# Prologue synchronisation of the masked graph attention kernel: buffers shared between the normalised rows and the attention pipeline

A Trainium2 kernel in raw Bass, reviewed for correctness before it was run.

## The reference

~~~python
import numpy as np
import jax
import jax.numpy as jnp
def _softmax(x, axis=-1):
    return jax.nn.softmax(x, axis=axis)
def _gelu(x):
    return jax.nn.gelu(x, approximate=True)
def _silu(x):
    return jax.nn.silu(x)
def _sigmoid(x):
    return jax.nn.sigmoid(x)
def _layernorm(x, axis=-1, eps=1e-5):
    m = jnp.mean(x, axis=axis, keepdims=True)
    v = jnp.var(x, axis=axis, keepdims=True)
    return (x - m) / jnp.sqrt(v + eps)
def _scatter_add(tgt, idx, src, axis=0):
    return tgt.at[idx].add(src)
def _segment_sum(src, seg, n):
    return jax.ops.segment_sum(src, seg, n)
kernel_name = 'mk_adj_preln_d1_adj_256_915fe2'
def setup_inputs(seed: int = 0):
    np.random.seed(seed)
    _w = jnp.asarray
    def _rec_inputs():
        import jax
        import jax.numpy as jnp
        _gk = jax.random.key(seed)
        x = -0.0005207 + 1.001 * jax.random.normal(jax.random.fold_in(_gk, 1), (8192, 256), jnp.float32)
        _w = (1.0 + jnp.arange(8192, dtype=jnp.float32)) ** -0.5
        _w = _w / _w.mean()
        _pij = jnp.clip(0.00195312 * _w[:, None] * _w[None, :], 0.0, 1.0)
        _a = jax.random.uniform(jax.random.fold_in(_gk, 2), (8192, 8192)) < _pij
        adj = _a.astype(jnp.int32)
        return x, adj
    x, adj = _rec_inputs()
    def _L0_gnn_setup():
        import jax, jax.numpy as jnp
        import numpy as np
        N, D = (8192, 256)
        NEG_BIG = -9000000000000000.0
        key = jax.random.key(seed)
        k1, k2, k3 = jax.random.split(key, 3)
        h = jax.random.normal(k1, (N, D), dtype=jnp.float32)
        adj = jax.random.randint(k2, (N, N), 0, 2, dtype=jnp.int32)
        bound = np.sqrt(6.0 / (2 * D + 1)).astype(np.float32)
        a = jax.random.uniform(k3, (2 * D, 1), dtype=jnp.float32, minval=-bound, maxval=bound)
        return {'h': h, 'adj': adj, 'a': a}
    _L0_gnn_all = _L0_gnn_setup()
    _L0_gnn_in = {k: v for k, v in _L0_gnn_all.items() if k in ('a', )}
    del _L0_gnn_all
    return {
        "x": x,
        "adj": adj,
        "L0_gnn_a": _L0_gnn_in["a"],
    }
def reference(x, adj, L0_gnn_a):
    import jax
    import jax.numpy as jnp
    def _L0_gnn_ref(h, adj, a):
        import jax, jax.numpy as jnp
        import numpy as np
        N, D = (8192, 256)
        NEG_BIG = -9000000000000000.0
        d = h.shape[1]
        h1 = h @ a[:d]
        h2 = h @ a[d:]
        e = jax.nn.leaky_relu(h1 + h2.T, negative_slope=0.01)
        attention = jnp.where(adj > 0, e, NEG_BIG)
        attention = jax.nn.softmax(attention, axis=1)
        return attention @ h
    h = jnp.maximum(_layernorm(x, axis=-1), 0.0)
    x = x + _L0_gnn_ref(h, adj, L0_gnn_a)
    return x
_drawn_inputs = setup_inputs
def setup_inputs(seed=0):
    import zlib
    import numpy as np
    out = dict(_drawn_inputs(seed))
    spreads = {}
    factors = {}
    for name, (base, spread) in spreads.items():
        noise = np.random.default_rng([zlib.crc32(name.encode()), seed]).standard_normal(out[name].shape)
        drawn = base * np.exp(spread * noise) if base else spread * noise
        out[name] = jnp.asarray(drawn.astype(out[name].dtype))
    for name, factor in factors.items():
        out[name] = (out[name] * factor).astype(out[name].dtype)
    return out
~~~

## The kernel before

This version failed with a data race:

~~~text
RaceCondition: Single-core race (core 0)
WRITE(E) without proper synchronization with prior op READ(E) which is DVE instruction #43, but this WRITE is only synchronized with DVE instructions through #41.
Prior Instruction I-1371 : DVE TensorScalarPtr out=[dt.float32r@h_lo_set+1032:[[16512, 128], [1, 256]]] in=[dt.float32@E_set+1024:[[2048, 128], [1, 256]], dt.float32@d_now_set:[[4, 128], [1, 1]], dt.float32@h_hi_set+1032:[[16512, 128], [1, 256]]] op0=AluOpType.mult reverse0=False op1=AluOpType.subtract reverse1=False apply_transpose=False is_tensor_scalar_addr=False is_scalar_tensor_tensor=True is_tensor_tensor_scan=False negate_second_output=False 
Current Instruction I-1375 : DVE TensorScalarPtr out=[dt.float32@E_set+1024:[[2048, 128], [1, 512]]] in=[dt.float32@r_rep_set:[[1024, 128], [1, 512]], dt.float32@q_all_set+2:[[64, 128], [1, 1]], dt.float32@floor_set:[[1, 128], [1, 1]]] op0=AluOpType.mult reverse0=False op1=AluOpType.max reverse1=False apply_transpose=False is_tensor_scalar_addr=False is_scalar_tensor_tensor=False is_tensor_tensor_scan=False negate_second_output=False 
~~~

~~~python
import concourse.bass as bass
from concourse import mybir
from contextlib import ExitStack
def masked_graph_attention(nc, x, adj, a, out):
    f32, f32r, i32, i8 = mybir.dt.float32, mybir.dt.float32r, mybir.dt.int32, mybir.dt.int8
    f8 = mybir.dt.float8e5
    ALU = mybir.AluOpType
    ACT = mybir.ActivationFunctionType
    ds = bass.ds
    P = 128
    N, D = x.shape
    G = 4
    BLK = P * G
    NB = N // BLK
    NI = NB // 2
    NT = N // P
    CI, PI = 2, 4
    CB, PB = CI * NI, PI * NI
    NTOT = NB * NI
    PAIR = 2 * BLK
    WC = D + 2
    HL, LL = 4, 2
    PS = 320
    ENDING = {0: [0, 1], 1: [2], 2: [3], 3: []}
    EPS = 1e-5
    SLOPE = 0.01
    HEADROOM = 35.0
    x_v = x.rearrange("(c p e) d -> c p (e d)", p=P, e=G)
    x_w = x.rearrange("(c p e) d -> c p e d", p=P, e=G)
    out_v = out.rearrange("(c p e) d -> c p (e d)", p=P, e=G)
    adj_v = adj.rearrange("(b p t) j -> b p t j", p=P, t=G)
    a_row = a.rearrange("k o -> o k")
    ctx = ExitStack()
    with ctx:
        def sb(name, shape, dt):
            return ctx.enter_context(nc.sbuf_tensor(name, shape, dt))
        def pb(name, shape, dt):
            return ctx.enter_context(nc.psum_tensor(name, shape, dt))
        def sem(name):
            return ctx.enter_context(nc.semaphore(name))
        h_hi = sb("h_hi", [P, NT, WC], f32r)
        h_lo = sb("h_lo", [P, NT, WC], f32r)
        adj_in = sb("adj_in", [P, CI, G, BLK], i32)
        mask8 = sb("mask8", [P, CI, G, BLK], f8)
        mask_words = mask8[:, :, :, :].rearrange("p c t j -> p (c t j)").bitcast(f32).rearrange(
            "p (c t w) -> p c t w", c=CI, t=G)
        E = sb("E", [P, 2, PAIR], f32)
        W = sb("W", [P, 2, PAIR], f32)
        w_hi = sb("w_hi", [P, HL, PAIR], f32r)
        w_lo = sb("w_lo", [P, LL, PAIR], f32r)
        r_rep = sb("r_rep", [P, 2, BLK], f32)
        ident = sb("ident", [P, P], f32)
        ones = sb("ones", [P, P], f32)
        a_rep = r_rep[:, 1, 0:2 * D]
        xb = sb("xb", [P, G, D], f32)
        hb = sb("hb", [P, G, D], f32)
        x_bufs = {1: W[:, 0, :].rearrange("p (e d) -> p e d", e=G)}
        h_bufs = {1: E[:, 1, :].rearrange("p (e d) -> p e d", e=G)}
        hmean, hshare = hb[:, 0, :], hb[:, 1, :]
        rb_later = hb[:, 2:4, :].rearrange("p a (u i) -> p (a u) i", i=P)
        rb_first = W[:, 1, 0:BLK].rearrange("p (t i) -> p t i", t=G)
        stage = sb("stage", [P, G, WC], f32)
        r_all = sb("r_all", [P, NT], f32)
        q_all = sb("q_all", [P, NT], f32)
        bst = sb("bst", [P, G, 6], f32)
        mv = sb("mv", [P, G, 2], f32)
        rstd = sb("rstd", [P, G], f32)
        nmean = sb("nmean", [P, G], f32)
        shift = sb("shift", [P, G], f32)
        zeros = sb("zeros", [P, G], f32)
        mhalf = sb("mhalf", [P, G], f32)
        h12 = sb("h12", [P, 2, G], f32)
        anorm = sb("anorm", [P, 2], f32)
        nshift = sb("nshift", [P, 2], f32)
        nsum = sb("nsum", [P, 1], f32)
        floor = sb("floor", [P, 1], f32)
        eps = sb("eps", [P, G], f32)
        d_now = sb("d_now", [P, G], f32)
        half = sb("half", [P, 2], f32)
        zrow = sb("zrow", [P, G], f32)
        den = sb("den", [P, G], f32)
        rinv = sb("rinv", [P, G], f32)
        acc = pb("acc", [P, G, 512], f32)
        T = pb("T", [P, CI, BLK], f32)
        T8 = T[:, :, :].rearrange("p c w -> p (c w)").bitcast(i8).rearrange("p (c i e) -> p c e i", c=CI, e=G)
        rep = pb("rep", [P, BLK], f32)
        hs_ps = pb("hs_ps", [P, 512], f32)
        junk = rep[:, :].rearrange("p (u d) -> p u d", u=2)
        s_a = sem("a_loaded")
        s_adj = [sem(f"adj_loaded{i}") for i in range(CI)]
        s_x = sem("x_loaded")
        s_x1 = sem("x1_loaded")
        s_const = sem("constants_ready")
        s_pool = sem("pool_step")
        s_mask = sem("mask_ready")
        s_gate = sem("convert_gate")
        s_vgate = sem("aggregate_gate")
        s_T = sem("mask_transposed")
        s_e = sem("e_ready")
        s_w = sem("w_ready")
        s_hi = sem("hi_ready")
        s_lo = sem("lo_ready")
        s_lop = sem("lo_pool_ready")
        s_used = sem("pair_used")
        s_acc = sem("acc_done")
        s_free = sem("acc_evacuated")
        s_den = sem("den_step")
        s_rinv = sem("rinv_ready")
        s_fin = sem("finish_step")
        s_y = sem("rows_normalised")
        s_o = sem("out_ready")
        s_stored = sem("x_buffer_free")
        s_rb = sem("rb_ready")
        s_rep = sem("rep_ready")
        s_rr = sem("r_rep_ready")
        s_bn = sem("bn_done")
        s_st = sem("stats_ready")
        s_rs = sem("rstd_ready")
        s_z = sem("normed")
        s_dot = sem("row_sums_done")
        s_ex = sem("exps_ready")
        s_hsum = sem("h_summed")
        s_hh = sem("h_hi_ready")
        s_hl = sem("h_lo_ready")
        s_ns = sem("nshift_ready")
        s_fl = sem("floor_ready")
        s_hs = sem("hsum_ready")
        block = ctx.enter_context(nc.Block())
        def run(eng, iteration):
            def one(b, first_block, last_block):
                iteration(b, 0, first_block, last_block, True, False)
                with eng.Fori(1, NI - 1) as it:
                    iteration(b, it, first_block, last_block, False, False)
                iteration(b, NI - 1, first_block, last_block, False, True)
            one(0, True, False)
            with eng.Fori(1, NB - 1) as b:
                one(b, False, False)
            one(NB - 1, False, True)
        @block.sync
        def _(sp):
            def load_x(c):
                if isinstance(c, int):
                    if c >= 2:
                        sp.wait_ge(s_z, 1 if c == 2 else c)
                    sp.dma_start(x_bufs.get(c, xb[:, :, :]), x_w[c]).then_inc(s_x1 if c == 1 else s_x, 16)
                else:
                    sp.wait_ge(s_z, c)
                    sp.dma_start(xb[:, :, :], x_w[c]).then_inc(s_x, 16)
            def load_adj(b, it, kc, wait):
                n = b * NI + it
                if wait:
                    sp.wait_ge(s_mask, n * CI + kc - 1)
                sp.dma_start(adj_in[:, kc, :, :], adj_v[b, :, :, ds((it * CI + kc) * BLK, BLK)]).then_inc(
                    s_adj[kc], 16)
            def iteration(b, it, first_block, last_block, first, last):
                for kc in range(CI):
                    if first_block:
                        c = it * CI + kc
                        load_x(c)
                        if first and kc == 0:
                            sp.dma_start(a_rep, a_row.partition_broadcast(P)).then_inc(s_a, 16)
                    load_adj(b, it, kc, not (first_block and first))
                if last and first_block:
                    sp.wait_ge(s_z, NB)
                    sp.sem_inc(s_stored, 16)
            run(sp, iteration)
            sp.wait_ge(s_stored, 16 * (NB + 1))
        @block.gpsimd
        def _(pool):
            nc.gpsimd.memset(ident[:], 0.0).then_inc(s_pool, 1)
            nc.gpsimd.memset(ones[:], 1.0)
            nc.gpsimd.memset(mhalf[:], -0.5)
            nc.gpsimd.memset(half[:], 0.5)
            nc.gpsimd.memset(eps[:], EPS)
            nc.gpsimd.memset(zeros[:], 0.0)
            nc.gpsimd.memset(h_hi[:, :, D + 1:WC].bitcast(f32), 0.0)
            nc.gpsimd.memset(h_lo[:, :, D + 1:WC].bitcast(f32), 0.0)
            pool.wait_ge(s_pool, 1)
            nc.gpsimd.affine_select(out=ident[:], in_=ident[:], compare_op=ALU.not_equal, fill=1.0, base=0,
                                    pattern=[[-1, P]], channel_multiplier=1).then_inc(s_const, 1)
            pool.wait_ge(s_const, 1)
            pool.wait_ge(s_dot, 2)
            nc.gpsimd.tensor_tensor(nshift[:], anorm[:], half[:], ALU.pow).then_inc(s_pool, 1)
            pool.wait_ge(s_pool, 2)
            nc.gpsimd.tensor_scalar(anorm[:], nshift[:], -(1.0 - SLOPE) * float(D) ** 0.5, HEADROOM,
                                    ALU.mult, ALU.add).then_inc(s_pool, 1)
            pool.wait_ge(s_pool, 3)
            nc.gpsimd.tensor_scalar(nshift[:], anorm[:], 0.0, None, ALU.min).then_inc(s_pool, 1)
            pool.wait_ge(s_pool, 4)
            nc.gpsimd.tensor_tensor(nsum[:], nshift[:, 0:1], nshift[:, 1:2], ALU.add).then_inc(s_ns, 1)
            def norm(c):
                pool.wait_ge(s_st, c + 1)
                if not isinstance(c, int) or c > 0:
                    pool.wait_ge(s_z, c)
                nc.gpsimd.tensor_tensor(rstd[:], mv[:, :, 1], eps[:], ALU.add).then_inc(s_pool, 1)
                nc.gpsimd.tensor_tensor(nmean[:], zeros[:], mv[:, :, 0], ALU.subtract)
                pool.wait_ge(s_pool, 2 * c + 5)
                nc.gpsimd.tensor_tensor(rstd[:], rstd[:], mhalf[:], ALU.pow).then_inc(s_pool, 1)
                pool.wait_ge(s_pool, 2 * c + 6)
                nc.gpsimd.tensor_tensor(shift[:], nmean[:], rstd[:], ALU.mult).then_inc(s_rs, 1)
            def spread_r(b):
                if isinstance(b, int) and b == 0:
                    pool.wait_ge(s_ex, 1)
                else:
                    if isinstance(b, int) and b == 1:
                        pool.wait_ge(s_hl, NB)
                    pool.wait_ge(s_rep, b)
                pool.wait_ge(s_const, 1)
                rb = rb_first if isinstance(b, int) and b == 0 else rb_later
                nc.gpsimd.tensor_copy(rb, r_all[:, ds(G * b, G)].unsqueeze(2).to_broadcast([P, G, P])
                                      ).then_inc(s_rb, 1)
            def subtract(g, k, early):
                pool.wait_ge(s_hi, g + 1)
                if not early:
                    pool.wait_ge(s_used, g + 1 - LL)
                nc.gpsimd.tensor_tensor(w_lo[:, k % LL, PAIR - PS:PAIR], W[:, k % 2, PAIR - PS:PAIR],
                                        w_hi[:, k % HL, PAIR - PS:PAIR].bitcast(f32), ALU.subtract).then_inc(s_lop, 1)
            def finish(b, t):
                i = G * b + t
                if t == 0:
                    pool.wait_ge(s_x, 16 * (NB + b))
                pool.wait_ge(s_y, i + 1)
                nc.gpsimd.tensor_tensor(xb[:, t, :], xb[:, t, :], stage[:, t, 0:D], ALU.add).then_inc(s_fin, 1)
                pool.wait_ge(s_fin, i + 1)
                nc.gpsimd.tensor_tensor(xb[:, t, :], xb[:, t, :], hshare, ALU.add).then_inc(s_o, 1)
            def iteration(b, it, first_block, last_block, first, last):
                n = b * NI + it
                if first and not last_block and first_block:
                    norm(0)
                    norm(1)
                    spread_r(0)
                if (last if first_block else first) and not last_block:
                    spread_r(b + 1)
                for k in range(PI):
                    if first_block and not last:
                        c = it * CI + k // 2 + 2
                        if k % 2 == 0:
                            norm(c)
                    subtract(n * PI + k, k, first_block and first and k < LL)
                    if last and not first_block:
                        for t in ENDING[k]:
                            finish(b - 1, t)
            run(pool, iteration)
            for t in range(G):
                finish(NB - 1, t)
        @block.scalar
        def _(act):
            act.wait_ge(s_ns, 1)
            nc.scalar.activation(floor[:], nsum[:], ACT.Exp).then_inc(s_fl, 1)
            def h_rows(c):
                h = h_bufs.get(c, hb) if isinstance(c, int) else hb
                xs = x_bufs.get(c, xb) if isinstance(c, int) else xb
                act.wait_ge(s_rs, c + 1)
                if not isinstance(c, int) or c > 1:
                    act.wait_ge(s_hl, 1 if isinstance(c, int) and c == 2 else c)
                    act.wait_ge(s_hsum, 1 if isinstance(c, int) and c == 2 else c)
                for e in range(G):
                    last = nc.scalar.activation(h[:, e, :], xs[:, e, :], ACT.Relu, bias=shift[:, e:e + 1],
                                                scale=rstd[:, e:e + 1])
                last.then_inc(s_z, 1)
            def exps(c):
                k = ds(G * c, G)
                act.wait_ge(s_dot, 2 * G * (c + 1) + 2)
                if not isinstance(c, int) or c > 0:
                    act.wait_ge(s_hl, c)
                nc.scalar.activation(d_now[:], h12[:, 1, :], ACT.Exp, scale=SLOPE)
                nc.scalar.activation(r_all[:, k], h12[:, 0, :], ACT.Exp, bias=nshift[:, 0:1], scale=1.0 - SLOPE)
                nc.scalar.activation(q_all[:, k], h12[:, 1, :], ACT.Exp, bias=nshift[:, 1:2], scale=1.0 - SLOPE
                                     ).then_inc(s_ex, 1)
            def round_h(c):
                h = h_bufs.get(c, hb) if isinstance(c, int) else hb
                act.wait_ge(s_ex, c + 1)
                for e in range(G):
                    nc.scalar.activation(h_hi[:, ds(G * c + e, 1), 0:D].rearrange("p o d -> p (o d)"), h[:, e, :],
                                         ACT.Copy, scale=d_now[:, e:e + 1])
                nc.scalar.activation(h_hi[:, ds(G * c, G), D], d_now[:], ACT.Copy).then_inc(s_hh, 1)
            def convert(n, kc, wait):
                act.wait_ge(s_adj[kc], 16 * (n + 1))
                if wait:
                    act.wait_ge(s_T, n * CI + kc - 1)
                act.sem_inc(s_gate, 1)
                nc.scalar.activation(mask8[:, kc, :, :].rearrange("p t j -> p (t j)"),
                                     adj_in[:, kc, :, :].rearrange("p t j -> p (t j)"),
                                     ACT.Copy, bias=-0.5, scale=1.0, saturate=False).then_inc(s_mask, 1)
            def round_w(g, k, wait):
                act.wait_ge(s_w, g + 1)
                if wait:
                    act.wait_ge(s_used, g + 1 - HL)
                nc.scalar.activation(w_hi[:, k % HL, :], W[:, k % 2, :], ACT.Copy).then_inc(s_hi, 1)
            def copy_r(b):
                if isinstance(b, int) and b == 1:
                    act.wait_ge(s_dot, 2 * G * NB + 2)
                act.wait_ge(s_rep, b + 1)
                nc.scalar.activation(r_rep[:, b % 2, :], rep[:, :], ACT.Copy).then_inc(s_rr, 1)
            def evacuate(b):
                for t in range(G):
                    if t < G - 1:
                        act.wait_ge(s_acc, (G - 1) * b + t + 1)
                    else:
                        act.wait_ge(s_used, (b + 1) * PB)
                    if t == 0:
                        if not isinstance(b, int) or b > 0:
                            act.wait_ge(s_o, G * b)
                    nc.scalar.activation(stage[:, t, :], acc[:, t, 0:WC], ACT.Copy).then_inc(s_free, 1)
            def normalise(b, t):
                i = G * b + t
                if t == 0:
                    act.wait_ge(s_rinv, b + 1)
                if not isinstance(b, int) or i > 0:
                    act.wait_ge(s_o, i)
                nc.scalar.activation(stage[:, t, 0:D], stage[:, t, 0:D], ACT.Copy, scale=rinv[:, t:t + 1])
                nc.scalar.activation(hshare, hmean, ACT.Copy, scale=zrow[:, t:t + 1]).then_inc(s_y, 1)
            def load_x_again(b):
                act.wait_ge(s_stored, 16 * (b + 1))
                act.dma_start(xb[:, :, :].rearrange("p e d -> p (e d)"), x_v[b]).then_inc(s_x, 16)
            def store(b):
                act.wait_ge(s_o, G * (b + 1))
                act.dma_start(out_v[b], xb[:, :, :].rearrange("p e d -> p (e d)")).then_inc(s_stored, 16)
            def iteration(b, it, first_block, last_block, first, last):
                n = b * NI + it
                if first_block and first:
                    h_rows(0)
                    h_rows(1)
                    exps(0)
                    round_h(0)
                    convert(0, 0, False)
                    copy_r(0)
                    exps(1)
                    round_h(1)
                for kc in range(CI):
                    if not (last_block and last and kc == 1):
                        convert(n + (kc + 1) // CI, (kc + 1) % CI, not (first_block and first and kc == 0))
                    for k in (2 * kc, 2 * kc + 1):
                        if last and first_block and k == 1:
                            copy_r(b + 1)
                            if first_block:
                                act.wait_ge(s_hsum, NB)
                                act.wait_ge(s_hl, NB)
                                nc.scalar.activation(hmean, hs_ps[:, 0:D], ACT.Copy, scale=1.0 / N
                                                     ).then_inc(s_hs, 1)
                        if first_block and not last and k % 2 == 1:
                            exps(it * CI + kc + 2)
                            round_h(it * CI + kc + 2)
                        round_w(n * PI + k, k, not (first_block and first))
                        if last and not first_block:
                            for t in ENDING[k]:
                                normalise(b - 1, t)
                        if first_block and not last and k % 2 == 0:
                            h_rows(it * CI + kc + 2)
                        if first and not first_block and k == 1:
                            evacuate(b - 1)
                if last and not first_block:
                    store(b - 1)
                if first and not first_block:
                    load_x_again(b - 1)
                    if not last_block:
                        copy_r(b + 1)
            run(act, iteration)
            evacuate(NB - 1)
            load_x_again(NB - 1)
            for t in range(G):
                normalise(NB - 1, t)
            store(NB - 1)
        @block.vector
        def _(dve):
            def stats(c):
                xs = x_bufs.get(c, xb) if isinstance(c, int) else xb
                if isinstance(c, int) and c == 1:
                    dve.wait_ge(s_x1, 16)
                else:
                    dve.wait_ge(s_x, 16 if isinstance(c, int) and c == 0 else 16 * c)
                if not isinstance(c, int) or c > 0:
                    dve.wait_ge(s_rs, c)
                for e in range(G):
                    last = nc.vector.bn_stats(bst[:, e, :], xs[:, e, :])
                last.then_inc(s_bn, 1)
                dve.wait_ge(s_bn, c + 1)
                dve.sem_inc(s_vgate, 1)
                for e in range(G):
                    last = nc.vector.bn_aggr(mv[:, e, :], bst[:, e, :])
                last.then_inc(s_st, 1)
            def scores(c):
                h = h_bufs.get(c, hb) if isinstance(c, int) else hb
                dve.wait_ge(s_z, c + 1)
                if not isinstance(c, int) or c > 0:
                    dve.wait_ge(s_ex, c)
                for e in range(G):
                    for j in range(2):
                        dve.wait_ge(s_dot, 2 * G * c + 2 * e + j + 1)
                        nc.vector.scalar_tensor_tensor(junk[:, j, :], h[:, e, :], 1.0, a_rep[:, j * D:(j + 1) * D],
                                                       ALU.mult, ALU.mult, accum_out=h12[:, j, e:e + 1]
                                                       ).then_inc(s_dot, 1)
            def rest_h(c):
                h = h_bufs.get(c, hb) if isinstance(c, int) else hb
                dve.wait_ge(s_hh, c + 1)
                nc.vector.tensor_tensor(h_lo[:, ds(G * c, G), D], d_now[:],
                                        h_hi[:, ds(G * c, G), D].bitcast(f32), ALU.subtract)
                for e in range(G):
                    tile = ds(G * c + e, 1)
                    last = nc.vector.scalar_tensor_tensor(
                        h_lo[:, tile, 0:D].rearrange("p o d -> p (o d)"), h[:, e, :], d_now[:, e:e + 1],
                        h_hi[:, tile, 0:D].rearrange("p o d -> p (o d)").bitcast(f32), ALU.mult, ALU.subtract)
                last.then_inc(s_hl, 1)
            def factors(b, c, g, k):
                if not isinstance(g, int) or g > 1:
                    dve.wait_ge(s_w, g - 1)
                for u in range(2):
                    e = 2 * (k % 2) + u
                    last = nc.vector.tensor_scalar(E[:, k % 2, u * BLK:(u + 1) * BLK], r_rep[:, b % 2, :],
                                                   q_all[:, ds(G * c + e, 1)], floor[:], ALU.mult, ALU.max)
                last.then_inc(s_e, 1)
            def weights(c_tot, g, k, wait):
                dve.wait_ge(s_T, c_tot + 1)
                dve.wait_ge(s_e, g + 1)
                if wait:
                    dve.wait_ge(s_lo, g - 1)
                    dve.wait_ge(s_lop, g - 1)
                kc = k // 2
                e0 = 2 * (k % 2)
                nc.vector.scalar_tensor_tensor(W[:, k % 2, :].rearrange("p (e i) -> p e i", e=2),
                                               T8[:, kc, e0:e0 + 2, :], 0.0,
                                               E[:, k % 2, :].rearrange("p (e i) -> p e i", e=2),
                                               ALU.is_gt, ALU.mult).then_inc(s_w, 1)
            def subtract(g, k, early):
                dve.wait_ge(s_hi, g + 1)
                if not early:
                    dve.wait_ge(s_used, g + 1 - LL)
                nc.vector.tensor_tensor(w_lo[:, k % LL, 0:PAIR - PS], W[:, k % 2, 0:PAIR - PS],
                                        w_hi[:, k % HL, 0:PAIR - PS].bitcast(f32), ALU.subtract).then_inc(s_lo, 1)
            def denominators(b):
                dve.wait_ge(s_free, G * (b + 1))
                if not isinstance(b, int) or b > 0:
                    dve.wait_ge(s_y, G * b)
                nc.vector.tensor_scalar(zrow[:], stage[:, :, D], 0.0, None, ALU.is_equal).then_inc(s_den, 1)
                dve.wait_ge(s_den, 2 * b + 1)
                nc.vector.tensor_tensor(den[:], zrow[:], stage[:, :, D], ALU.add).then_inc(s_den, 1)
                dve.wait_ge(s_den, 2 * b + 2)
                nc.vector.reciprocal(rinv[:], den[:]).then_inc(s_rinv, 1)
            dve.wait_ge(s_a, 16)
            for j in range(2):
                nc.vector.scalar_tensor_tensor(junk[:, j, :], a_rep[:, j * D:(j + 1) * D], 1.0,
                                               a_rep[:, j * D:(j + 1) * D], ALU.mult, ALU.mult,
                                               accum_out=anorm[:, j:j + 1]).then_inc(s_dot, 1)
            stats(0)
            stats(1)
            scores(0)
            rest_h(0)
            dve.wait_ge(s_fl, 1)
            dve.wait_ge(s_rr, 1)
            factors(0, 0, 0, 0)
            scores(1)
            rest_h(1)
            def iteration(b, it, first_block, last_block, first, last):
                n = b * NI + it
                for k in range(PI):
                    kc = k // 2
                    g = n * PI + k
                    c = it * CI + kc
                    prologue = first_block and not last
                    if not (first_block and first and k < 2):
                        subtract(g - 2, (k + 2) % 4, first_block and first)
                    if k < PI - 1:
                        factors(b, it * CI + (k + 1) // 2, g + 1, k + 1)
                    elif not last:
                        factors(b, it * CI + CI, g + 1, 0)
                    elif not last_block:
                        dve.wait_ge(s_rr, b + 2)
                        factors(b + 1, 0, g + 1, 0)
                    if first_block and k % 2 == 0 and (not last or k == 0) and not (first and k == 0):
                        rest_h(c + 1)
                    if prologue and k % 2 == 0:
                        stats(c + 2)
                    if prologue and k % 2 == 1:
                        scores(c + 2)
                    weights(n * CI + kc, g, k, not (first_block and first and k < 2))
                if first and not first_block:
                    denominators(b - 1)
            run(dve, iteration)
            for k in range(2, 4):
                subtract(NTOT * PI - 4 + k, k, False)
            denominators(NB - 1)
        @block.tensor
        def _(pe):
            pe.wait_ge(s_const, 1)
            def transpose_mask(n, kc, wait):
                g = n * CI + kc
                pe.wait_ge(s_mask, g + 1)
                if wait:
                    pe.wait_ge(s_w, 2 * (g - 1))
                for t in range(G):
                    last = nc.tensor.transpose(T[:, kc, t * P:(t + 1) * P], mask_words[:, kc, t, :], ident[:])
                last.then_inc(s_T, 1)
            def lay_out_r(b):
                pe.wait_ge(s_rb, b + 1)
                if not isinstance(b, int) or b > 0:
                    pe.wait_ge(s_rr, b)
                rb = rb_first if isinstance(b, int) and b == 0 else rb_later
                for t in range(G):
                    last = nc.tensor.transpose(rep[:, t * P:(t + 1) * P], rb[:, t, :], ident[:])
                last.then_inc(s_rep, 1)
            def sum_h(c, start, stop):
                h = h_bufs.get(c, hb) if isinstance(c, int) else hb
                pe.wait_ge(s_z, c + 1)
                for e in range(G):
                    last = nc.tensor.matmul(hs_ps[:, 0:D], ones[:], h[:, e, :], start=start and e == 0,
                                            stop=stop and e == G - 1, skip_group_check=True)
                last.then_inc(s_hsum, 1)
            def products(b, c, g, k, start, stop, fresh):
                pe.wait_ge(s_hi, g + 1)
                pe.wait_ge(s_lo, g + 1)
                pe.wait_ge(s_lop, g + 1)
                for t in range(G):
                    if start and not fresh:
                        pe.wait_ge(s_free, G * (b - 1) + t + 1)
                    for u in range(2):
                        tile = G * c + 2 * (k % 2) + u
                        cols = slice(u * BLK + t * P, u * BLK + (t + 1) * P)
                        rhs_hi = h_hi[:, ds(tile, 1), :].rearrange("p o w -> p (o w)")
                        rhs_lo = h_lo[:, ds(tile, 1), :].rearrange("p o w -> p (o w)")
                        nc.tensor.matmul(acc[:, t, 0:WC], w_hi[:, k % HL, cols], rhs_hi,
                                         start=start and u == 0, stop=False)
                        nc.tensor.matmul(acc[:, t, 0:WC], w_hi[:, k % HL, cols], rhs_lo, start=False, stop=False)
                        last = nc.tensor.matmul(acc[:, t, 0:WC], w_lo[:, k % LL, cols], rhs_hi,
                                                start=False, stop=stop and u == 1)
                    if stop and t < G - 1:
                        last.then_inc(s_acc, 1)
                last.then_inc(s_used, 1)
            def iteration(b, it, first_block, last_block, first, last):
                n = b * NI + it
                if first_block and first:
                    lay_out_r(0)
                    transpose_mask(0, 0, False)
                    sum_h(0, True, False)
                    transpose_mask(0, 1, False)
                    sum_h(1, False, False)
                if last and first_block:
                    lay_out_r(b + 1)
                for k in range(PI):
                    kc = k // 2
                    c = it * CI + kc
                    if first_block:
                        if not last and k % 2 == 0:
                            sum_h(c + 2, False, False)
                        pe.wait_ge(s_hl, c + 1)
                    products(b, c, n * PI + k, k, first and k == 0, last and k == PI - 1, first_block)
                    if k % 2 == 0 and not (last_block and last):
                        transpose_mask(n + 1, kc, True)
                    if k == 1 and first and not first_block and not last_block:
                        lay_out_r(b + 1)
            run(pe, iteration)
_INS = ['x', 'adj', 'L0_gnn_a']
def kernel(**inputs):
    import numpy as _np
    import concourse.bacc as _bacc
    from concourse import mybir as _mybir
    from concourse.bass_utils import run_bass_kernel_spmd as _run
    nc = _bacc.Bacc("TRN2", target_bir_lowering=False, num_devices=1)
    arrays, args = {}, []
    for name in _INS:
        v = _np.ascontiguousarray(inputs[name])
        arrays[f"in_{name}_dram"] = v
        args.append(nc.dram_tensor(f"in_{name}_dram", v.shape, _mybir.dt.from_np(v.dtype), kind="ExternalInput").ap())
    shape = inputs["x"].shape
    args.append(nc.dram_tensor("out_dram", shape, _mybir.dt.from_np(_np.dtype("float32")), kind="ExternalOutput").ap())
    masked_graph_attention(nc, *args)
    r = _run(nc, [arrays], core_ids=[0])
    return r.results[0]["out_dram"]
~~~

## The change

The kernel computes layer norm, ReLU and a masked softmax attention over 8192 nodes. To fit SBUF it lends parts of `E` and `W` to the rows and inputs of chunk 1, and part of `r_rep` to `a`, before the attention pipeline uses them. This revision makes the first writes into `E[:, 1, :]` and `W[:, 0, :]` wait until chunk 1's rows and inputs have been consumed. It also moves the column sum of chunk 1 ahead of the second mask transpose, so that the new wait is met early.

~~~diff
--- before.py
+++ after.py
@@ -403,8 +403,11 @@
                 last.then_inc(s_hl, 1)
             def factors(b, c, g, k):
                 if not isinstance(g, int) or g > 1:
                     dve.wait_ge(s_w, g - 1)
+                elif g == 1:
+                    dve.wait_ge(s_hl, 2)
+                    dve.wait_ge(s_hsum, 2)
                 for u in range(2):
                     e = 2 * (k % 2) + u
                     last = nc.vector.tensor_scalar(E[:, k % 2, u * BLK:(u + 1) * BLK], r_rep[:, b % 2, :],
                                                    q_all[:, ds(G * c + e, 1)], floor[:], ALU.mult, ALU.max)
@@ -414,8 +417,11 @@
                 dve.wait_ge(s_e, g + 1)
                 if wait:
                     dve.wait_ge(s_lo, g - 1)
                     dve.wait_ge(s_lop, g - 1)
+                elif k == 0:
+                    dve.wait_ge(s_z, 2)
+                    dve.wait_ge(s_st, 2)
                 kc = k // 2
                 e0 = 2 * (k % 2)
                 nc.vector.scalar_tensor_tensor(W[:, k % 2, :].rearrange("p (e i) -> p e i", e=2),
                                                T8[:, kc, e0:e0 + 2, :], 0.0,
@@ -530,10 +536,10 @@
                 if first_block and first:
                     lay_out_r(0)
                     transpose_mask(0, 0, False)
                     sum_h(0, True, False)
+                    sum_h(1, False, False)
                     transpose_mask(0, 1, False)
-                    sum_h(1, False, False)
                 if last and first_block:
                     lay_out_r(b + 1)
                 for k in range(PI):
                     kc = k // 2
~~~

## The check

The check is the build for the chip, then a run in the instruction-level simulator with its race detector on. The run must end, and the outputs must be finite and agree with the reference within bounds. The ways it can end:

A. it passes
B. a data race: two accesses to the same memory (SBUF, PSUM or DRAM) that nothing orders, a PSUM bank conflict among them
C. a semaphore race: a wait that different increments can meet, or an increment or clear that is not ordered with a wait and can change what the wait sees
D. deadlock or hang: instructions wait on each other for ever, whether the build finds the cycle, the simulator stops, or the run times out
E. NaN or inf turns up in an output or on the way
F. wrong values: finite, but they differ from the reference by more than the check allows
G. a read of memory that was never written or still holds another tile's data, or an access out of bounds
H. the build refuses the kernel: no space, an operand or instruction that the hardware rules do not allow, or a check of the builder such as low-precision accumulation
I. the chip stops the program with an error

## The review, before the run

**The reported race.** `h_bufs[1]` is `E[:, 1, :]`. Its readers are `scores(1)`, `round_h(1)`, `rest_h(1)` and `sum_h(1)`. `factors` with g = 1 now waits `s_hl` 2, which covers `rest_h(1)` and, through `s_hh` and `s_dot`, the other ACT and DVE readers. `s_hsum` 2 covers PE. This place is closed.

**W.** `weights(0)` overwrites x chunk 1. `s_z` 2 covers `h_rows(1)`, and `s_st` 2 covers `bn_stats`. `weights(1)` overwrites `rb_first`; `s_T` 1 is issued after `lay_out_r(0)` in PE order. Safe.

**Deadlock in the prologue.** `s_hsum` 2 needs `lay_out_r(0)`, `transpose_mask(0, 0)`, `sum_h(0)` and `sum_h(1)`. These need `s_rb` 1, `s_mask` 1 and `s_z` 2, none of which waits on `factors(1)`. There is no cycle. Tracing its 0 and 1, `weights(2)` gets `s_T` 2 and `products(0)` gets `s_lo` 1 from the DVE's k = 2. Safe.

**Steady state.**
- E slots: `s_w` g-1. W slots: `s_lo` and `s_lop` g-1.
- `w_hi`: `s_used` g-3. `w_lo`: `s_used` g-1.
- T banks: `s_w` 2(g-1), matching two pairs per chunk.
- `adj_in`: `s_mask` 2n+kc-1. `mask8`: `s_T` 2n+kc-1.
- `d_now`: `s_hl` c. `h12`: `s_ex` c. junk halves: `s_dot`.
- acc banks: `s_free` against `s_acc` and `s_used`.
- `s_pool`: four increments before `norm(0)`, then 2c+5 and 2c+6.
- `s_x`: 15 first-block loads, then 16(NB+b).

All counts agree.

**`hb` at the end of block 0 deserves the least trust.** `h_rows(c)` reuses `hb` only after both `s_hl` and `s_hsum`. `hmean` also waits `s_hsum` NB. But `spread_r(1)` on Pool writes `rb_later`, which is `hb[:, 2:4, :]`, after only `pool.wait_ge(s_hl, NB)`, `pool.wait_ge(s_rep, b)` and `pool.wait_ge(s_const, 1)`. PE's `sum_h(15)` reads all four rows of `hb`, e = 2 and 3 included.

Does anything else order the two?
- PE at it = 6 runs `sum_h(14)`, `products(24)`, a transpose, `products(25)`, `sum_h(15)`, `products(26)`.
- Pool's last wait on PE before `spread_r(1)` is in `subtract(27)`: `s_used` >= 27+1-2 = 26. That is met by `products(25)`, immediately before `sum_h(15)`.
- `s_hl` 16 comes from `rest_h(15)` at it = 7, k = 0. DVE's latest wait there is `subtract(26)`, `s_used` 25. Its `s_T` reaches only 14, from it = 5.
- `s_hh` 16 comes from ACT's `round_h(15)`. ACT then knows `s_hsum` 15, which is `sum_h(14)`, and `s_used` 23. Its `s_hsum` NB wait comes later, at it = 7, k = 1.
- `s_rep` 1 is only `lay_out_r(0)`.

No path reaches `sum_h(15)`. Larger observed values do not rescue it: `products(26)` needs `s_lo` 27 from DVE's `subtract(26)`, so `s_used` cannot exceed 26 when DVE makes its last wait on it. Probably the sum finishes first and values come out right, but the detector judges ordering. The missing line is a wait on `s_hsum` NB in `spread_r(1)`.

**Later blocks.** `stage`, `zrow`, `rinv`, `hshare` and `xb` are ordered by `s_o`, `s_y`, `s_rinv`, `s_stored`. `copy_r(b+1)` follows `s_w` past block b-1's last factors. Safe.

**Layout and numerics.** Byte e of a transposed word matches column 4p+e. The weight factors as d·max(rq, floor), and rows with zero denominator take the mean. PSUM uses eight banks. SBUF is about 207 KiB per partition, within the roughly 208 KiB that the Trainium skill's SBUF page gives as usable.

Chances: A 9%, B 82%, C 2%, D 2%, E 1%, F 2%, G 1%, H 1%, I 0%.

Forecast: B

## The result

The version failed with a data race.

~~~text
RaceCondition: Single-core race (core 0)
WRITE(hb) without proper synchronization with prior op READ(hb) which is PE instruction #751, but this WRITE is only synchronized with PE instructions through #748.
Prior Instruction I-2701 :  PE Matmult out=[dt.float32@hs_ps_set:[[512, 128], [1, 256]]] in=[dt.float32@hb_set+512:[[1024, 128], [1, 256]], dt.float32@ones_set:[[128, 128], [1, 128]]] start_tensor_calc=False stop_tensor_calc=False tile_size=(128, 128) tile_position=(0, 0) 
Current Instruction I-359 :  PL TensorCopy wait:S[constants_ready]>=1 out=[dt.float32@hb_set+512:[[1024, 128], [1, 512]]] in=[dt.float32@r_all_set+4:[[64, 128], [1, 4], [0, 128]]]  update:S[rb_ready]++1
~~~

## The repair

A later version passed the same check. Against the failing version:

~~~diff
--- before.py
+++ after.py
@@ -204,6 +204,7 @@
                 else:
                     if isinstance(b, int) and b == 1:
                         pool.wait_ge(s_hl, NB)
+                        pool.wait_ge(s_hsum, NB)
                     pool.wait_ge(s_rep, b)
                 pool.wait_ge(s_const, 1)
                 rb = rb_first if isinstance(b, int) and b == 0 else rb_later
~~~

## Why

**The fault.** `hb` serves more than one user at the end of block 0. It holds the normalised rows of chunk 15, and its second half is lent out by `rb_later = hb[:, 2:4, :].rearrange("p a (u i) -> p (a u) i", i=P)`. Pool writes that half in `spread_r(1)`, after these waits:

`pool.wait_ge(s_hl, NB)`
`pool.wait_ge(s_rep, b)`
`pool.wait_ge(s_const, 1)`

`s_hl` 16 says that DVE has finished `rest_h(15)`. Through `s_hh` it also covers ACT's reads. `s_rep` 1 covers only `lay_out_r(0)`. None of them covers `sum_h(15)`, in which PE reads all four rows of `hb`.

**The tool's numbers.** Here NB = 16 and NI = 8. Count PE's transposes and matmuls from 1:

- The prologue has `lay_out_r(0)`, two `transpose_mask` and two `sum_h`, four instructions each: 20.
- Each trip it = 0 to 6 has two `sum_h` (8), four `products` of 4·2·3 = 24 (96) and two `transpose_mask` (8): 112. After it = 5 the count is 20 + 6·112 = 692.
- At it = 6, `sum_h(14)` ends at 696, `products` for g = 24 at 720, a mask transpose at 724, and `products` for g = 25 at 748.
- `sum_h(15)` is then #749 to #752, for e = 0 to 3.

So #751 reads row e = 2, which is `hb_set+512`. #749 and #750 read rows 0 and 1, which the Pool write does not touch.

The write starts at `hb_set+512` and is 512 elements wide. Pool's latest knowledge of PE comes from `subtract` for g = 27, `pool.wait_ge(s_used, g + 1 - LL)`, with value 26. The last matmul of g = 25 meets it, and that is #748. The message gives the same number.

**Relation to the change.** The race was not introduced by it. `spread_r` stands unchanged in the version before, whose run stopped earlier on `E`. Both orders of `sum_h(1)` and `transpose_mask(0, 1)` put 20 instructions in the prologue. The new report concerns another buffer, so the `E` report no longer comes first.

**The repair.** It is one line, `pool.wait_ge(s_hsum, NB)`. `sum_h` increments `s_hsum` once per chunk, on its last matmul, so 16 means that `sum_h(15)` is done. That orders the Pool write after every PE read of chunk 15. It is a real ordering through the reader's own semaphore, not a silenced check.

It makes no cycle. `sum_h(15)` stands at it = 6, before the `lay_out_r(1)` at it = 7 that waits for Pool's `s_rb` 2. The version with this line passed.

**Not settled.** No run shows whether the failing version computed wrong values. No run separates the change's own lines, so whether the `s_z` and `s_st` waits or the reordering were each needed is open.

## On a chip

It could do harm on a chip: the engines run unsynchronised, as the Trainium skill's overview page says, so Pool could overwrite rows that PE has not yet read and spoil the sum in `hs_ps`. By the code that sum becomes `hmean` and reaches the output only where `zrow` is 1, that is in rows with a zero denominator. Code order lets PE reach `sum_h(15)` straight after the matmul that releases Pool's last `s_used` wait, so damage may be rare, but no chip run is shown.

## The review in hindsight

The review was right in letter, place and missing line. What decided it was asking of the lent half of `hb` who else reads it, then listing the main paths by which Pool could know of PE: "That is met by `products(25)`, immediately before `sum_h(15)`." The tool's "only synchronized with PE instructions through #748" is that same matmul.

It also kept its attention on code the diff did not touch. After closing the reported race on `E`, it checked the borrowed views of `W` and `hb` too.

There is a small gap. "Larger observed values do not rescue it" is argued for DVE's wait on `s_used` only. Pool's own wait was taken at its written value of 26, with no word on whether Pool could see 27 there. The tool's count agrees with the written value, so the gap cost nothing.

## What to carry to other kernels

When one buffer is lent to a second user, list every engine that reads its first contents and find a wait for each; a semaphore from DVE says nothing about PE unless DVE had waited for PE late enough, directly or through another engine. A race report may name one race of several, so after repairing it, check the other borrowed views in the same way, in lines the change leaves alone too. To test a suspected gap, take the writer's waits on the reader's engine, direct or through other engines, and count which instruction meets the one that reaches furthest.
